# A change to a kernel

A Trainium2 kernel in raw Bass. Each change is traced through the code before it is run; then its result is given, and at the end why.

## The inputs

From the reference program:

~~~python
kernel_name = 'mk_seq_preln_d1_jaxref_r4_9ed6d1'
_drawn_inputs = setup_inputs
def setup_inputs(seed: int=0):
    np.random.seed(seed)
    _w = jnp.asarray
    def _L0_attn_setup():
        import jax, jax.numpy as jnp
        import numpy as np
        DIM = 256
        HEADS = 16
        DIM_HEAD = 64
        DIM_INNER = HEADS * DIM_HEAD
        def rms_norm(x, gamma):
            eps = 1e-12
            norm = jnp.maximum(jnp.linalg.norm(x, axis=-1, keepdims=True), eps)
            return x / norm * x.shape[-1] ** 0.5 * (gamma + 1.0)
        key = jax.random.key(seed)
        k1, k2, k3 = jax.random.split(key, 3)
        x = jax.random.normal(k1, (2, 512, DIM), dtype=jnp.float32)
        gamma = jnp.zeros((DIM,), dtype=jnp.float32)
        w_qkv = jax.random.normal(k2, (DIM, DIM_INNER * 3), dtype=jnp.float32) * DIM ** (-0.5)
        w_out = jax.random.normal(k3, (DIM_INNER, DIM), dtype=jnp.float32) * DIM_INNER ** (-0.5)
        return {'x': x, 'gamma': gamma, 'w_qkv': w_qkv, 'w_out': w_out}
    _L0_attn_in = _L0_attn_setup()
    def _L0_ffn_setup():
        import jax, jax.numpy as jnp
        import numpy as np
        NUM_EXPERTS = 8
        TOP_K = 2
        key = jax.random.key(seed)
        ks = jax.random.split(key, 4)
        B, S, H, F = (4, 1024, 256, 1024)
        x = jax.random.normal(ks[0], (B, S, H), dtype=jnp.float32)
        router_w = jax.random.normal(ks[1], (H, NUM_EXPERTS), dtype=jnp.float32) * 0.02
        w1 = jax.random.normal(ks[2], (H, F), dtype=jnp.float32) * 0.02
        b1 = jnp.zeros((F,), dtype=jnp.float32)
        w2 = jax.random.normal(ks[3], (F, H), dtype=jnp.float32) * 0.02
        b2 = jnp.zeros((H,), dtype=jnp.float32)
        return {'x': x, 'router_w': router_w, 'w1': w1, 'b1': b1, 'w2': w2, 'b2': b2}
    _L0_ffn_in = _L0_ffn_setup()
    _d = {'L0_attn_x': _L0_attn_in['x'], 'L0_attn_gamma': _L0_attn_in['gamma'], 'L0_attn_w_qkv': _L0_attn_in['w_qkv'], 'L0_attn_w_out': _L0_attn_in['w_out'], 'L0_ffn_router_w': _L0_ffn_in['router_w'], 'L0_ffn_w1': _L0_ffn_in['w1'], 'L0_ffn_b1': _L0_ffn_in['b1'], 'L0_ffn_w2': _L0_ffn_in['w2'], 'L0_ffn_b2': _L0_ffn_in['b2']}
    _x0 = _d['L0_attn_x']
    _d['L0_attn_x'] = jax.random.normal(jax.random.fold_in(jax.random.key(seed), 1), (8, 512, 256), dtype=_x0.dtype)
    del _x0
    return _d
def setup_inputs(seed=0):
    import zlib
    import numpy as np
    out = dict(_drawn_inputs(seed))
    spreads = {'L0_attn_gamma': (0.0, 0.416), 'L0_ffn_b1': (0.0, 0.1), 'L0_ffn_b2': (0.0, 0.1)}
    factors = {'L0_ffn_router_w': 8.0}
    for name, (base, spread) in spreads.items():
        noise = np.random.default_rng([zlib.crc32(name.encode()), seed]).standard_normal(out[name].shape)
        drawn = base * np.exp(spread * noise) if base else spread * noise
        out[name] = jnp.asarray(drawn.astype(out[name].dtype))
    for name, factor in factors.items():
        out[name] = (out[name] * factor).astype(out[name].dtype)
    return out
~~~

## The kernel

This version passes the check below. Parts that the changes do not touch are left out, as marked.

~~~python
from contextlib import ExitStack
import concourse.bass as bass
from concourse import mybir
F32 = mybir.dt.float32
F32R = mybir.dt.float32r
ALU = mybir.AluOpType
ACT = mybir.ActivationFunctionType
AX = mybir.AxisListType
P = 128
B, SEQ, D = 8, 512, 256
HEADS, DH = 16, 64
INNER = HEADS * DH
FF = 1024
EXPERTS = 8
TT = SEQ // P
KT = D // P
FT = FF // P
PAIRS = HEADS // 2
NPAIR = B * PAIRS
NHEAD = B * HEADS
NUNIT = 2 * NHEAD
SPB = 2 * HEADS
# ... lines 23 to 29 left out
SPLIT_STEP = 13
FIRST_STEP = -10
LAST_STEP = NUNIT // 2 + 1
STEPS = NUNIT // 2
# ... lines 34 to 39 stand in the diff
WARM = {FIRST_STEP: 12}
PS_SCORE = (0, 2)
# ... lines 42 to 48 left out
PS_LAST_OUT = (3, 1)
def odd_banks(step):
# ... lines 51 to 86 stand in the diff
    for part in range(2):
        task = ("out", NPAIR // 2 - 1, part)
        index[task] = len(index)
# ... lines 90 to 92 left out
def layer_kernel(nc, x, gamma_cols, w_qkv, w_out, router_w, w1, b1_cols, w2, b2_rows, ident, out):
    aux_at, aux_index, bank_of, last_out = plan_aux()
# ... lines 95 to 105 left out
    with ExitStack() as ctx:
        def sb(name, shape, dt, scope=ctx):
            return scope.enter_context(nc.sbuf_tensor(name, shape, dt))
        def sem(name):
            return ctx.enter_context(nc.semaphore(name))
        ps = ctx.enter_context(nc.psum_tensor("ps", [P, 8, 512], F32))
        wbig_parts = sb("wbig", [P, 2, KT * 3 * INNER], F32R)
        wbig = [wbig_parts[:, 0, :], wbig_parts[:, 1, :]]
        wqkv = [w[:, :].rearrange("p (k n) -> p k n", k=KT) for w in wbig]
# ... lines 115 to 133 left out
        xT = [sb("xT_hi", [P, KT, SEQ], F32R), sb("xT_lo", [P, KT, SEQ], F32R)]
        QL, QH, KH, KL = range(4)
# ... lines 136 to 138 left out
        NHALF = 3
        pT = [sb("pT_hi", [P, NHALF, 2 * TT, 2 * P], F32R), sb("pT_lo", [P, NHALF, 2 * TT, 2 * P], F32R)]
        att = ctx.enter_context(ExitStack())
        vbuf = sb("vbuf", [P, 2, TT, 4, 2 * DH], F32R, att)
# ... lines 143 to 148 left out
        negmax = sb("negmax", [P, 4, 2], F32, att)
# ... lines 150 to 158 left out
        def hidden(part, f):
            assert (STEPS - 2) % NHALF == 0
            place = 2 * (f % TT)
# ... lines 162 to 210 left out
        s_xlo = sem("later_input_lo")
        s_score = sem("scores_done")
        s_max = sem("rowmax_done")
        s_exp = sem("exp_done")
        s_inv = sem("rowinv_done")
        s_prob = sem("probabilities_normalised")
# ... lines 217 to 222 stand in the diff
        s_head = sem("pair_output_added")
        s_atthi = sem("attT_hi_done")
        s_att = sem("attT_done")
        s_auxfull = sem("aux_block_in_psum")
        s_auxhi = sem("aux_hi_done")
        s_aux = sem("aux_block_done")
        s_added = sem("output_block_added")
# ... lines 230 to 246 left out
        block = ctx.enter_context(nc.Block())
# ... lines 248 to 250 left out
        def aux_bank(block_no):
            return bank_of[block_no]
        def done_no(*task):
            return other_tasks.index(task) + 1
        def added_no(quarter, part):
            return out_tasks.index(("out", quarter, part)) + 1
# ... lines 257 to 279 left out
        nth_in_stage = [stage_of[:i].count(stage_of[i]) for i in range(N_CHUNKS)]
# ... lines 281 to 287 stand in the diff
        first_stage.append(xres[:, 0:2, :])
# ... lines 289 to 303 left out
        def wait_weight_split(eng, i):
            if i in POOL_CHUNKS:
                eng.wait_ge(s_wlo_pool, POOL_CHUNKS.index(i) + 1)
            else:
                eng.wait_ge(s_wlo, i + 1 - sum(j < i for j in POOL_CHUNKS))
        def load_weight(sp, i):
            if nth_in_stage[i]:
                wait_weight_split(sp, max(j for j in range(i) if stage_of[j] == stage_of[i]))
            elif stage_of[i] == 1:
                sp.wait_ge(s_auxfull, aux_index[("xt", KT - 1)] + 1)
# ... lines 314 to 318 left out
        def weight_slots(slot):
            return slot_of_chunks.get(slot, [])
        def ln_task(slot):
            if slot < FIRST_SLOT + SPB // 2:
                return (0, slot - FIRST_SLOT) if 0 <= slot - FIRST_SLOT < 9 else None
            b, rel = divmod(slot, SPB)
            return (b + 1, LN_SLOTS[rel]) if rel in LN_SLOTS and 0 <= b < B else None
        def split_step(step):
            b, rel = divmod(step, SPB_STEPS)
            return b + 1 if rel == SPLIT_STEP + (b == B - 1) and 0 <= b < B else None
# ... lines 329 to 336 stand in the diff
        def halves_of(pair):
            first = 2 * pair % NHALF
            return (slice(0, 3, 2), True) if first == 2 else (slice(first, first + 2), False)
        def pair_tokens(pair, tile):
            tile = (tile + 2) % TT if halves_of(pair)[1] else tile
            return slice(tile * P, (tile + 1) * P)
# ... lines 343 to 350 stand in the diff
        def even_tile(n):
            t, u = divmod(n, 2)
            return [p[:, t % NHALF, :, u * P:(u + 1) * P].rearrange("p a (r q) -> p a r q", r=2) for p in pT]
# ... lines 354 to 360 left out
        def _(sp):
# ... lines 362 to 373 left out
            def regroup(pair):
                if pair >= 1:
                    sp.wait_ge(s_att, pair)
                for h, dst in ((0, (att_hi_v, att_lo_v)), (1, (att_lo_v, att_hi_v))):
                    sp.wait_ge(s_halves, 2 * pair + h + 1)
                    for part in range(2):
                        sp.dma_start(dst[part][h * DH:(h + 1) * DH, :],
                                     halves_out[part * DH:(part + 1) * DH, h, :]).then_inc(s_merge, 16)
# ... lines 382 to 432 left out
            def spread_logits(c):
# ... lines 434 to 436 left out
                blocks = r_blocks[:, :, 0:2 * EXPERTS].rearrange("p (t g) e -> p g t e", t=TT)
                for g in range(P // QUAD):
                    sp.dma_start(r_parts[g * QUAD:(g + 1) * QUAD], blocks[:, g]).then_inc(s_frt, 16)
# ... lines 440 to 445 left out
            sp.wait_ge(s_pv, STEPS)
# ... lines 447 to 451 left out
            for c in range(B):
# ... lines 453 to 457 left out
                if c == 0:
                    sp.wait_ge(s_added, added_no(NPAIR // 2 - 1, 1))
# ... lines 460 to 470 left out
            sp.wait_ge(s_out[1], 32 * (B // 2) + 16)
# ... lines 472 to 481 stand in the diff
                if n == 0:
                    pe.wait_ge(s_auxhi, done_no("k", 0))
                    pe.wait_ge(s_q_first_hi, 1)
                elif tile == 0:
# ... lines 486 to 497 stand in the diff
                    if n == 0 and q_part == QL:
# ... lines 499 to 536 stand in the diff
                    for r in range(2):
                        rows = slice(r * DH, (r + 1) * DH)
                        ins = pe.transpose(ps[:, bank + r, a * DH:(a + 1) * DH],
                                           prob[rows, n % NPROB, a * P:(a + 1) * P], identity[rows, rows])
                        if a == 2 * TT - 1:
                            ins.then_inc(s_pt, 1)
            def weighted_values(pair):
                quad = pair // 2
                pe.wait_ge(s_aux, done_no("v", quad, 1))
                for h in range(2):
                    pe.wait_ge(s_ptlo, 2 * min(TT * pair + TT + h, NUNIT))
                    if pair == NPAIR - 1:
                        pe.wait_ge(s_added, added_no(NPAIR // 2 - 2, 1))
                    for part in range(2):
                        for k in range(TT):
                            ins = pe.matmul(ps[:, value_bank(pair, h), :], vbuf[:, quad % 2, k, pair % 2 * 2 + h, :],
# ... lines 553 to 558 stand in the diff
                    if (i, j) == (0, 0):
# ... lines 560 to 562 left out
                    for k in range(KT):
                        pe.wait_ge(s_xt_lo if j else s_xt_hi, KT * (halves_in - 1) + k + 1)
# ... lines 565 to 594 stand in the diff
                    pe.wait_ge(s_const, 16 * N_CONST)
                    for t in (2 * half, 2 * half + 1):
# ... lines 597 to 600 left out
                elif kind in "qk":
                    pair, = args
# ... lines 603 to 610 stand in the diff
                    elif pair == 0:
                        for half in range(2):
# ... lines 613 to 625 stand in the diff
                    if quad == 0:
                        pe.wait_ge(s_first_lo_pool, 3)
                    elif quad < PAIRS // 2:
# ... lines 629 to 634 left out
                elif kind == "out":
                    quarter, part = args
                    wait_weight_split(pe, 6 if quarter < 2 else 7)
                    if part == 0:
                        pe.wait_ge(s_att, 2 * quarter + 2)
# ... lines 640 to 644 left out
                ins.then_inc(s_auxfull, 1)
            def last_outs():
                pe.wait_ge(s_gelu, FT)
                pe.wait_ge(s_att, NPAIR)
                for block_no, _, _, _, part in last_out:
# ... lines 650 to 654 left out
                    ins.then_inc(s_auxfull, 1)
            def wait_x2_split(c):
                if c == 0:
                    pe.wait_ge(s_xlo, B)
                else:
                    pe.wait_ge(s_fxtlo, c)
            def route(c):
# ... lines 662 to 664 left out
                else:
                    pe.wait_ge(s_exp, 2 * NUNIT)
# ... lines 667 to 672 left out
            def up(c, f):
                n = c * FT + f
                if n == 0:
                    wait_x2_split(0)
                    wait_weight_split(pe, 9)
                    pe.wait_ge(s_exp, 2 * NUNIT - 2)
                if n >= 2:
                    pe.wait_ge(s_gelu, n - 1)
                if n == FT + 1:
                    pe.wait_ge(s_added, len(out_tasks))
# ... lines 683 to 686 left out
            def down(c, tile):
# ... lines 688 to 690 left out
                bank = ps[:, down_bank(c, tile), :]
# ... lines 692 to 707 left out
                    ins.then_inc(s_down, 1)
# ... lines 709 to 723 stand in the diff
                        scores(n)
# ... lines 725 to 732 stand in the diff
                if step == LAST_STEP:
                    up(0, tail + 1)
                if pair_at(step) is not None:
# ... lines 736 to 746 left out
            for c in range(B):
# ... lines 748 to 751 left out
                if c == 0:
                    wait_weight_split(pe, N_CHUNKS - 1)
                    pe.wait_ge(s_added, added_no(NPAIR // 2 - 2, 1))
                    pe.wait_ge(s_halves, STEPS)
# ... lines 756 to 764 left out
        def _(act):
            def aux_hi(block_no, place, kind, *args):
                if kind == "out":
                    return
                if (kind, *args) == ("q", 0):
                    act.wait_ge(s_q_first_full, 1)
                else:
                    act.wait_ge(s_auxfull, block_no + 1)
                bank = ps[:, aux_bank(block_no), :]
                if kind == "xt":
                    tokens = slice(args[0] * SEQ // 2, (args[0] + 1) * SEQ // 2)
# ... lines 776 to 780 left out
                elif kind == "q":
# ... lines 782 to 785 left out
                    if start:
# ... lines 787 to 789 left out
                        act.wait_ge(s_auxfull, block_no + 1)
# ... lines 791 to 794 left out
                elif kind == "v":
                    quad, part = args
                    if part == 0 and quad >= 2:
                        act.wait_ge(s_pv, 4 * (quad - 1))
# ... lines 799 to 806 left out
            def transposed_hi(n):
                t = n // 2
                act.wait_ge(s_pt, 2 * n + 2)
                if n % 2 == 0:
                    if t >= NHALF:
                        act.wait_ge(s_pv, 2 * ((t - NHALF) // 2) + 2)
                    act.activation(even_tile(n)[0], two_bank_blocks(tile_banks(n)), ACT.Copy).then_inc(s_pthi, 2)
                    return
                for r in range(2):
                    act.activation(odd_tiles(n)[r][0], bank_blocks(tile_banks(n) + r), ACT.Copy).then_inc(s_pthi, 1)
            def exp(n):
                act.wait_ge(s_max, n + 1)
                if n >= NPROB:
# ... lines 820 to 826 stand in the diff
                act.wait_ge(s_pv, 2 * pair + h + 1)
                if h == 0 and pair >= 1:
                    act.wait_ge(s_merge, 64 * pair)
                act.activation(halves_out[:, h, :], ps[:, value_bank(pair, h), :], ACT.Copy).then_inc(s_halves, 1)
            def gelu(n):
# ... lines 832 to 839 left out
            def split_weights(slot):
                for g in {FIRST_SLOT + 2: (0,), -7: (1,)}.get(slot, ()):
                    first_weights(g)
                for i in weight_slots(slot):
                    if i not in POOL_HI:
                        split_weight(i)
# ... lines 846 to 852 stand in the diff
                        exp(2)
# ... lines 854 to 859 stand in the diff
                    transposed_hi(2 * step - 3)
                if 0 <= 2 * step - 2 < NUNIT and step != 1:
                    transposed_hi(2 * step - 2)
                split_weights(2 * step)
                if step == LAST_STEP:
# ... lines 865 to 871 stand in the diff
                if pair_at(step) is not None and step < LAST_STEP:
                    copy_halves(pair_at(step), 0)
# ... lines 874 to 882 left out
            def router_exp(c):
                act.wait_ge(s_frs, c + 1)
                act.activation(r_exp[:, :, :], r_shift[:, :, :], ACT.Exp).then_inc(s_fre, 1)
# ... lines 886 to 897 left out
        def _(pool):
            pool.memset(halves[:, :], -0.5).then_inc(s_half, 1)
            pool.wait_ge(s_half, 1)
            def powers(n, tiles=slice(0, TT)):
                pool.wait_ge(s_var, n + 1)
                pool.tensor_tensor(ln_scale[:, tiles], ln_var[:, tiles], halves[:, tiles], ALU.pow).then_inc(s_pow, 1)
# ... lines 904 to 909 left out
            def hidden_hi(n):
                c, f = divmod(n, FT)
                pool.wait_ge(s_gelu, n + 1)
                if c == 0 and f in (0, TT):
                    pool.wait_ge(s_pv, 2 * NPAIR - 2 if f == 0 else 2 * NPAIR)
# ... lines 915 to 918 left out
            def split_weight(i):
                hi_part, lo_part = weight_chunk(i)[1]
                if i in POOL_HI:
                    wait_weight_loaded(pool, i)
                    if i >= 8:
                        pool.wait_ge(s_auxfull, aux_index[("qk"[i - 8], NPAIR - 1)] + 1)
                    times(hi_part, weight_stage(i), 1.0).then_inc(s_whi, 1)
                pool.wait_ge(s_whi, i + 1)
                pool.tensor_tensor(lo_part, weight_stage(i), hi_part, ALU.subtract).then_inc(s_wlo_pool, 1)
            def normalise_prob(n):
                pool.wait_ge(s_inv, n + 1)
                for j in range(2):
                    p = prob[:, n % NPROB, j * SEQ:(j + 1) * SEQ]
                    times(p, p, rowinv[:, n % 4, j:j + 1]).then_inc(s_prob, 1)
            def attention_out(pair):
                pool.wait_ge(s_merge, 64 * (pair + 1))
                pool.tensor_tensor(att_hi_v[:, :], att_hi_v[:, :], att_lo_v[:, :], ALU.add).then_inc(s_head, 1)
                pool.wait_ge(s_head, pair + 1)
                if pair >= NATT:
                    pool.wait_ge(s_auxfull, aux_index[("out", (pair - NATT) // 2, 1)] + 1)
                times(attT[0][:, pair % NATT, :], att_hi_v[:, :], 1.0).then_inc(s_atthi, 1)
                pool.wait_ge(s_atthi, pair + 1)
                pool.tensor_tensor(attT[1][:, pair % NATT, :], att_hi_v[:, :], attT[0][:, pair % NATT, :],
                                   ALU.subtract).then_inc(s_att, 1)
            def input_hi(m):
                pool.wait_ge(s_spread, N_SPREAD * m)
# ... lines 945 to 951 stand in the diff
                if 0 <= 2 * step - 1 < NUNIT:
                    normalise_prob(2 * step - 1)
                if pair_at(step - 2) is not None and step < STEPS:
                    attention_out(pair_at(step - 2))
                task = ln_task(2 * step - 1)
                if 2 * step - 1 == LAST_LN_SLOT + 1:
                    powers(B + 2)
                elif task == (0, 4):
# ... lines 960 to 963 left out
                    pool.wait_ge(s_xn_first, TT)
# ... lines 965 to 972 stand in the diff
                    input_hi(split_step(step))
                if 0 <= 2 * step < NUNIT:
# ... lines 975 to 992 left out
        def _(dve):
# ... lines 994 to 998 left out
            dve.memset(pT[0][:, 0, 0:2, :].bitcast(F32), 0.0).then_inc(s_warm, 1)
# ... lines 1000 to 1019 left out
            def aux_done(block_no, place, kind, *args):
                bank = ps[:, aux_bank(block_no), :]
                if kind == "out":
                    quarter, part = args
# ... lines 1024 to 1058 left out
                ins.then_inc(s_aux, 1)
# ... lines 1060 to 1065 left out
            def input_lo(m):
                for k in range(KT):
                    dve.wait_ge(s_xhi, KT * (m - 1) + k + 1)
                    ins = lo(by_group(xT[1])[:, k], xn_turned[:, k], by_group(xT[0])[:, k], gain[:, k:k + 1] if m < B else None)
                ins.then_inc(s_xlo, 1)
# ... lines 1071 to 1083 left out
            def transposed_lo(n):
                if n % 2 == 0:
                    hi_part, lo_part = even_tile(n)
                    dve.wait_ge(s_pthi, 2 * n + 2)
                    lo(lo_part, two_bank_blocks(tile_banks(n)), hi_part).then_inc(s_ptlo, 2)
                    return
                for r in range(2):
                    hi_part, lo_part = odd_tiles(n)[r]
                    dve.wait_ge(s_pthi, 2 * n + r + 1)
# ... lines 1093 to 1099 stand in the diff
                dve.reciprocal(rowinv[:, n % 4, :], rowsum[:, n % 4, :]).then_inc(s_inv, 1)
# ... lines 1101 to 1107 left out
            def slot_tasks(slot):
# ... lines 1109 to 1118 left out
                task = ln_task(slot)
                if task:
# ... lines 1121 to 1139 left out
                    elif step in (6, 8):
# ... lines 1141 to 1143 left out
                        for t in (step - 6, step - 5):
                            ins = normalise_by_block(t) if b else normalise(xn[:, t, :], xb[:, t, :], t)
                            if b == 0:
# ... lines 1147 to 1153 stand in the diff
                    row_max(2)
                    aux_done(*late_blocks(0)[0])
# ... lines 1156 to 1160 left out
                else:
# ... lines 1162 to 1176 left out
                        transposed_lo(2 * step - 2)
                    if step % 2 and 0 <= 2 * step + 1 < NUNIT:
# ... lines 1179 to 1192 stand in the diff
                    dve.wait_ge(s_frt, 16 * (P // QUAD) * c)
                dve.transpose(r_blocks[:, :, :].rearrange("p j e -> p (j e)"), ps[0:QUAD, PS_ROUTER, :])\
# ... lines 1195 to 1216 left out
            def base(c):
# ... lines 1218 to 1242 left out
            for c in range(B):
                first = len(HIDDEN_SLOTS) if c == 0 else 0
# ... lines 1245 to 1290 left out
    get = lambda name: np.asarray(inputs[name])
# ... lines 1292 to 1305 left out
    args = [nc.dram_tensor(k, v.shape, mybir.dt.from_np(v.dtype), kind="ExternalInput").ap()
            for k, v in arrays.items()]
# ... lines 1308 to 1311 left out
~~~

## The check

Each version is built for the chip and then run in the instruction-level simulator with its race detector on. The run must end, and the outputs must be finite and agree with the reference within bounds. A version can fail by a data race, a semaphore race, a deadlock, NaN or inf, wrong values, a read of memory that it has not written, or a refusal by the build. The simulator fills memory that was never written with NaN and refuses most reads of bytes that still belong to an earlier tile.

## Change 1, to the kernel above

~~~diff
--- before.py
+++ after.py
@@ -34,6 +34,10 @@
 SPB_STEPS = SPB // 2
 FIRST_SLOT = LN_SLOT - SPB
 LAST_SLOT = NUNIT + 3
+FIRST_CYCLE, LAST_CYCLE = 1, NPAIR - 2
+CYCLES = range(FIRST_CYCLE, LAST_CYCLE + 1)
+TERMS = ((0, 0), (1, 0), (0, 1))
+ROW_HALVES = (slice(0, DH), slice(DH, 2 * DH))
 UP_SLOT = NUNIT
 TAIL_UPS = 4
 QUAD = 32
@@ -51,36 +55,53 @@
     return PS_PT[0] if (step + 1) // 2 % 2 else PS_PT[1]
 def even_banks(step):
     return PS_PT[0] + PS_PT[1] - odd_banks(step)
+def in_turn(cycle, banks, turned):
+    return banks if cycle % 2 else turned
+def score_banks(n):
+    pair, tile = divmod(n, TT)
+    if pair not in CYCLES:
+        return PS_SCORE[n % 2]
+    return (in_turn(pair, 0, 2), in_turn(pair, 4, 6), in_turn(pair, 6, 4), in_turn(pair, 2, 0))[tile]
 def tile_banks(n):
-    return odd_banks((n + 3) // 2) if n % 2 else even_banks((n + 2) // 2)
+    pair, tile = divmod(n, TT)
+    cycle = pair + tile // 2
+    if cycle not in CYCLES:
+        return odd_banks((n + 3) // 2) if n % 2 else even_banks((n + 2) // 2)
+    return (in_turn(cycle, 0, 2), in_turn(cycle, 4, 6), in_turn(cycle, 6, 4), in_turn(cycle, 0, 2))[tile]
 def value_bank(pair, h):
+    if pair + 1 in CYCLES:
+        return in_turn(pair + 1, 6, 4) + h
     step = 2 * pair + 3
     return even_banks(step) if h else odd_banks(step) + 1
+def cycle_blocks(cycle):
+    query_key = in_turn(cycle, 2, 0)
+    blocks = [(query_key, "q", cycle + 1), (query_key + 1, "k", cycle + 1),
+              (in_turn(cycle, 4, 6), "v", (cycle + 1) // 2, (cycle + 1) % 2)]
+    if cycle >= 4:
+        blocks.append((in_turn(cycle, 5, 7), "out", (cycle - 4) // 2, cycle % 2))
+    return blocks
 def plan_aux():
     plan, index, bank_of = {}, {}, []
     for step in range(FIRST_STEP, LAST_STEP + 1):
+        if step // 2 in CYCLES:
+            for bank, *task in cycle_blocks(step // 2) if step % 2 == 0 else ():
+                index[tuple(task)] = len(index)
+                bank_of.append(bank)
+            continue
         blocks = []
         if step == -4:
             blocks += [(7, "xt", 0), (8, "xt", 1)]
         if step == -3:
             blocks += [(1, "k", 0), (9, "q", 0)]
         if step == 0:
-            blocks += [(5, "v", 0, 0), (6, "v", 0, 1)]
-        if step % 2 == 0 and step // 2 + 1 in range(1, NPAIR):
-            blocks += [(1, "q", step // 2 + 1), (3 if step else 4, "k", step // 2 + 1)]
-        if step % 4 == 3 and (step + 1) // 4 in range(1, NPAIR // 2):
-            blocks.append((1, "v", (step + 1) // 4, 0))
-        if step % 4 == 1 and step // 4 in range(1, NPAIR // 2):
-            blocks.append((1, "v", step // 4, 1))
-        for quarter in range(NPAIR // 2 - 1):
-            since = step - (4 * quarter + 8)
-            if quarter == NPAIR // 2 - 2 and since == 0:
-                blocks += [(1, "out", quarter, 0), (3, "out", quarter, 1)]
-            elif quarter < NPAIR // 2 - 2 and since in (0, 2):
-                blocks.append((2 if step < STEPS - 2 else 1, "out", quarter, since // 2))
+            blocks += [(1, "q", 1), (4, "k", 1), (5, "v", 0, 0), (6, "v", 0, 1)]
+        if step == STEPS - 2:
+            blocks.append((1, "out", NPAIR // 2 - 3, 1))
+        if step == STEPS:
+            blocks += [(1, "out", NPAIR // 2 - 2, 0), (3, "out", NPAIR // 2 - 2, 1)]
         for place, *task in sorted(blocks):
             index[tuple(task)] = len(index)
-            by_place = {1: odd_banks(step), 2: PS_SCORE[0], 3: odd_banks(step) + 1}
+            by_place = {1: odd_banks(step), 3: odd_banks(step) + 1}
             bank_of.append(PS_FIRST[tuple(task)] if tuple(task) in PS_FIRST else by_place[place])
             plan.setdefault(step, []).append((index[tuple(task)], place, *task))
     last_out = []
@@ -217,6 +238,8 @@
         s_pt = sem("probabilities_transposed")
         s_pthi = sem("pT_hi_done")
         s_ptlo = sem("pT_lo_done")
+        s_qk_first = sem("query_key_first_rows_done")
+        s_pv_first = sem("pv_first_rows_done")
         s_pv = sem("pv_done")
         s_halves = sem("halves_out_copied")
         s_merge = sem("halves_regrouped")
@@ -281,7 +304,7 @@
         loads_of = [KT] * 6 + [1] * (N_CHUNKS - 6)
         POOL_CHUNKS = (0, 1, 2, 3, 4, 5, 6, 7, 8, 9)
         POOL_HI = (1, 2, 3, 4, 5, 6, 7, 8, 9)
-        slot_of_chunks = {-4: [0], 1: [1], 3: [2], 5: [3], 7: [4], 11: [5], 15: [6], 19: [7]}
+        slot_of_chunks = {-4: [0], 1: [1], 3: [2], 5: [3], 9: [4], 13: [5], 17: [6], 21: [7]}
         slot_of_chunks.update({NUNIT - 7: [8], NUNIT - 2: [9]})
         HIDDEN_SLOTS = [UP_SLOT + 2, UP_SLOT + 3]
         first_stage = [v[:, :].rearrange("p (k c n) -> p k c n", k=KT, c=2) for v in (att_hi_v, att_lo_v)]
@@ -329,8 +352,6 @@
         def aux_of(step):
             blocks = aux_at.get(step, [])
             return [block for block in blocks if block[1] <= 3], [block for block in blocks if block[1] > 3]
-        def early_blocks(step):
-            return [block for block in aux_of(step)[0] if block[1:3] != (3, "k")]
         def pair_at(step):
             pair, odd = divmod(step - 3, 2)
             return pair if not odd and 0 <= pair < NPAIR else None
@@ -343,8 +364,14 @@
         def turned_blocks(step):
             return [block for block in aux_of(step)[1] if block[2] == "xt"]
         def late_blocks(step):
-            return [block for block in aux_at.get(step, [])
-                    if block[1:3] == (3, "k") or block[1] > 3 and block[2] != "xt"]
+            return [block for block in aux_of(step)[1] if block[2] != "xt"]
+        def cycle_task(kind, cycle):
+            task = next((task for _, *task in cycle_blocks(cycle) if task[0] == kind), None)
+            return task and (aux_index[tuple(task)], 0, *task)
+        def cycle_slots(cycle, half):
+            return range(4 * cycle + 2 * half, 4 * cycle + 2 * half + 2)
+        def cycle_input(cycle):
+            return cycle // (SPB // TT) + 1 if cycle % (SPB // TT) == SPLIT_STEP // 2 and cycle < LAST_CYCLE else None
         def odd_tiles(n):
             t, u = divmod(n, 2)
             return [[p[:, t % NHALF, :, u * P + r * DH:u * P + (r + 1) * DH] for p in pT] for r in range(2)]
@@ -472,10 +499,9 @@
         @block.tensor
         def _(pe):
             def products(dst, stationary, moving, first, last):
-                terms = [(0, 0), (1, 0), (0, 1)]
-                for n, (i, j) in enumerate(terms):
+                for n, (i, j) in enumerate(TERMS):
                     ins = pe.matmul(dst, stationary[i], moving[j], start=first and n == 0,
-                                    stop=last and n == len(terms) - 1)
+                                    stop=last and n == len(TERMS) - 1)
                 return ins
             def scores(n):
                 pair, tile = divmod(n, TT)
@@ -486,12 +512,23 @@
                     pe.wait_ge(s_aux, done_no("k", pair))
                 if n == 1:
                     pe.wait_ge(s_aux, done_no("q", 0))
-                if n >= 2:
+                if pair in CYCLES and n > TT:
+                    if tile == 0:
+                        pe.wait_ge(s_exp, 2 * (n - 1) + 2)
+                    elif tile == 1 and pair == FIRST_CYCLE:
+                        pe.wait_ge(s_ptlo, 2 * (n - TT) + 2)
+                    elif tile == 1:
+                        pe.wait_ge(s_halves, 2 * (pair - 2) + 2)
+                    elif tile == 2:
+                        pe.wait_ge(s_ptlo, 2 * (n - TT) + 2)
+                    else:
+                        pe.wait_ge(s_aux, done_no("k", pair + 1))
+                elif n == NUNIT - TT:
+                    pe.wait_ge(s_exp, 2 * (n - 1) + 2)
+                elif n == NUNIT - TT + 1:
+                    pe.wait_ge(s_ptlo, 2 * (n - 5) + 2)
+                elif n >= 2:
                     pe.wait_ge(s_exp, 2 * (n - 2) + 2)
-                if n % 2 == 0:
-                    for block in aux_of(n // 2 - 1)[0]:
-                        if block[1:3] == (2, "out"):
-                            pe.wait_ge(s_added, added_no(*block[3:]))
                 q0 = tile * P
                 part = nat[:, pair % 2]
                 for q_part, k_part in ((QH, KH), (QL, KH)):
@@ -499,38 +536,42 @@
                         pe.wait_ge(s_q_first, 1)
                     for h in range(2):
                         rows = slice(h * DH, (h + 1) * DH)
-                        pe.matmul(ps[:, PS_SCORE[n % 2] + h, :], part[rows, q_part, q0:q0 + P], part[rows, k_part, :],
+                        pe.matmul(ps[:, score_banks(n) + h, :], part[rows, q_part, q0:q0 + P], part[rows, k_part, :],
                                   start=q_part == QH, stop=False)
                 if n == 0:
                     pe.wait_ge(s_aux, done_no("k", 0))
                 for h in range(2):
                     rows = slice(h * DH, (h + 1) * DH)
-                    pe.matmul(ps[:, PS_SCORE[n % 2] + h, :], part[rows, QH, q0:q0 + P], part[rows, KL, :],
+                    pe.matmul(ps[:, score_banks(n) + h, :], part[rows, QH, q0:q0 + P], part[rows, KL, :],
                               start=False, stop=True).then_inc(s_score, 1)
             def transpose_prob(n):
                 bank = tile_banks(n)
-                step = (n + 3) // 2 if n % 2 else (n + 2) // 2
-                projected = [block[2:] for block in aux_of(step - 1)[0] if block[2] in "qkv"]
-                valued = pair_at(step - 1)
-                if step % 2:
-                    if n % 2 and n >= 3:
+                pair, tile = divmod(n, TT)
+                if n == 0:
+                    pass
+                elif n == 1:
+                    pe.wait_ge(s_aux, done_no("v", 0, 1))
+                elif pair + tile // 2 in CYCLES:
+                    if tile == 2 or tile == 0:
                         pe.wait_ge(s_ptlo, 2 * (n - 1) + 2)
-                    elif n >= 2:
-                        if projected:
-                            pe.wait_ge(s_aux, done_no(*projected[-1]))
-                        else:
-                            pe.wait_ge(s_ptlo, 2 * (n - 3) + 2)
-                        if step == STEPS - 1:
-                            pe.wait_ge(s_added, added_no(NPAIR // 2 - 3, 1))
+                    elif tile == 3:
+                        pe.wait_ge(s_exp, 2 * (TT * (pair + 1)) + 2)
+                    else:
+                        pe.wait_ge(s_aux, done_no(*cycle_task("v", pair)[2:]))
+                        if cycle_task("out", pair):
+                            pe.wait_ge(s_added, added_no(*cycle_task("out", pair)[3:]))
+                elif n == NUNIT - 6:
+                    pe.wait_ge(s_ptlo, 2 * (n - 1) + 2)
+                elif n == NUNIT - 5:
+                    pe.wait_ge(s_ptlo, 2 * (n - 1) + 2)
+                elif n == NUNIT - 4:
+                    pe.wait_ge(s_halves, 2 * (NPAIR - 3) + 2)
+                    pe.wait_ge(s_added, added_no(NPAIR // 2 - 3, 1))
+                elif n == NUNIT - 1:
+                    pe.wait_ge(s_ptlo, 2 * (n - 1) + 2)
                 else:
-                    if n == 1:
-                        pe.wait_ge(s_aux, done_no("v", 0, 1))
-                    elif n % 2 and projected:
-                        pe.wait_ge(s_aux, done_no(*projected[-1]))
-                    elif n >= 2:
-                        pe.wait_ge(s_ptlo, 2 * (n - 2) + 2)
-                    if valued is not None:
-                        pe.wait_ge(s_halves, 2 * valued + (1 if n % 2 else 2))
+                    pe.wait_ge(s_ptlo, 2 * (n - 2) + 2)
+                    pe.wait_ge(s_halves, 2 * (NPAIR - 2) + (1 if n % 2 else 2))
                 for a in range(2 * TT):
                     if a % TT == 0:
                         pe.wait_ge(s_prob, 2 * n + a // TT + 1)
@@ -553,6 +594,52 @@
                                             pT[part][:, halves_of(pair)[0], h * TT + k, :],
                                             start=part == 0 and k == 0, stop=part == 1 and k == TT - 1)
                     ins.then_inc(s_pv, 1)
+            def values_begin(pair):
+                pe.wait_ge(s_aux, done_no("v", pair // 2, 1))
+                pe.wait_ge(s_ptlo, 2 * (TT * pair + TT - 1) + 2)
+                pe.wait_ge(s_exp, 2 * (TT * (pair + 1) + 2) + 2)
+                values_half(pair, 0, s_pv_first)
+            def values_end(pair):
+                pe.wait_ge(s_pv_first, 2 * pair + 2)
+                values_half(pair, 1, s_pv)
+            def values_half(pair, phase, done):
+                for part in range(2):
+                    for k in range(TT):
+                        for r in range(2):
+                            h = r ^ phase
+                            ins = pe.matmul(ps[:, value_bank(pair, h), :],
+                                            vbuf[ROW_HALVES[r], pair // 2 % 2, k, pair % 2 * 2 + h, :],
+                                            pT[part][ROW_HALVES[r], halves_of(pair)[0], h * TT + k, :],
+                                            start=phase == 0 and part == 0 and k == 0,
+                                            stop=phase == 1 and part == 1 and k == TT - 1)
+                            if part == 1 and k == TT - 1:
+                                ins.then_inc(done, 1)
+            def query_key_begin(pair):
+                if pair == FIRST_CYCLE + 1:
+                    pe.wait_ge(s_exp, 2 * TT * FIRST_CYCLE)
+                else:
+                    pe.wait_ge(s_ptlo, 2 * (TT * (pair - 2)) + 2)
+                if pair % PAIRS == 0:
+                    pe.wait_ge(s_xlo, pair // PAIRS)
+                if pair in (2, 4, 6):
+                    wait_weight_split(pe, pair - 2)
+                query_key_half(pair, 0, s_qk_first)
+            def query_key_end(pair):
+                pe.wait_ge(s_qk_first, 2 * (pair - FIRST_CYCLE - 1) + 2)
+                query_key_half(pair, 1, s_auxfull)
+            def query_key_half(pair, phase, done):
+                banks = [aux_bank(aux_index[(kind, pair)]) for kind in "qk"]
+                for k in range(KT):
+                    for term, (i, j) in enumerate(TERMS):
+                        for r in range(2):
+                            what = r ^ phase
+                            base = what * INNER + pair % PAIRS * P
+                            ins = pe.matmul(ps[:, banks[what], :], wqkv[i][ROW_HALVES[r], k, base:base + P],
+                                            xT[j][ROW_HALVES[r], k, :],
+                                            start=phase == 0 and k == 0 and term == 0,
+                                            stop=phase == 1 and k == KT - 1 and term == len(TERMS) - 1)
+                            if k == KT - 1 and term == len(TERMS) - 1:
+                                ins.then_inc(done, 1)
             def first_product(dst, base, queries):
                 halves_in = 1 if queries.stop <= SEQ // 2 else 2
                 for i, j in ((0, 0), (0, 1), (1, 0)):
@@ -565,30 +652,18 @@
                         ins = pe.matmul(dst, wqkv[i][:, k, base:base + P], xT[j][:, k, queries],
                                         start=i + j == 0 and k == 0, stop=i == 1 and k == KT - 1)
                 return ins
-            def begin_keys(step, block_no, place, kind, pair):
-                pe.wait_ge(s_ptlo, 2 * (2 * step - 3) + 2)
-                base = INNER + pair % PAIRS * P
-                if pair in (2, 4, 6):
-                    wait_weight_split(pe, pair - 2)
-                products(ps[:, aux_bank(block_no), :], [w[:, 0, base:base + P] for w in wqkv],
-                         [v[:, 0, :] for v in xT], True, False)
-                pe.matmul(ps[:, aux_bank(block_no), :], wqkv[0][:, 1, base:base + P], xT[0][:, 1, :],
-                          start=False, stop=False)
             def aux(step, block_no, place, kind, *args):
                 tile = 2 * step - 3
-                begun = kind == "k" and any(block[2] == "out" for block in aux_of(step)[0])
                 same_bank = [task for task in other_tasks
                              if aux_index[task] < block_no and aux_bank(aux_index[task]) == aux_bank(block_no)]
-                if begun:
-                    pass
-                elif place == 2:
-                    pe.wait_ge(s_exp, 2 * (2 * step) + 1)
+                if step // 2 in CYCLES:
+                    pe.wait_ge(s_exp, 2 * (2 * step + 1) + (1 if kind == "v" else 2))
+                elif step == STEPS - 2:
+                    pe.wait_ge(s_halves, 2 * (NPAIR - 3) + 2)
                 elif place in (1, 3) and 0 <= tile < NUNIT:
                     pe.wait_ge(s_ptlo, 2 * tile + (1 if place == 1 else 2))
                 elif same_bank:
                     pe.wait_ge(s_aux, done_no(*same_bank[-1]))
-                if kind == "q" and args[0] % PAIRS == 0 and args[0]:
-                    pe.wait_ge(s_xlo, args[0] // PAIRS)
                 bank = ps[:, aux_bank(block_no), :]
                 if kind == "xt":
                     half, = args
@@ -603,8 +678,6 @@
                     base = (kind == "k") * INNER + pair % PAIRS * P
                     if pair == 1:
                         pe.wait_ge(s_first_lo_pool, 2)
-                    elif pair in (2, 4, 6):
-                        wait_weight_split(pe, pair - 2)
                     if pair == 0 and kind == "q":
                         first_product(ps[:, PS_Q_FIRST, 0:P], base, slice(0, P)).then_inc(s_q_first_full, 1)
                         ins = first_product(bank[:, P:], base, slice(P, SEQ))
@@ -613,13 +686,9 @@
                             tokens = slice(half * SEQ // 2, (half + 1) * SEQ // 2)
                             ins = first_product(bank[:, tokens], base, tokens)
                     else:
-                        if begun:
-                            pe.matmul(bank, wqkv[1][:, 1, base:base + P], xT[0][:, 1, :], start=False, stop=False)
-                            ins = pe.matmul(bank, wqkv[0][:, 1, base:base + P], xT[1][:, 1, :], start=False, stop=True)
-                        else:
-                            for k in range(KT):
-                                ins = products(bank, [w[:, k, base:base + P] for w in wqkv],
-                                               [v[:, k, :] for v in xT], k == 0, k == KT - 1)
+                        for k in range(KT):
+                            ins = products(bank, [w[:, k, base:base + P] for w in wqkv],
+                                           [v[:, k, :] for v in xT], k == 0, k == KT - 1)
                 elif kind == "v":
                     quad, part = args
                     base = 2 * INNER + quad % (PAIRS // 2) * 4 * DH
@@ -709,15 +778,40 @@
             def keep_warm(count):
                 for n in range(count):
                     pe.matmul(ps[:, PS_SCORE[1], :], pT[0][:, 0, 0, 0:P], pT[0][:, 0, 0:2, :], start=True, stop=True)
-            SCORE_TILES = {1: (4,), 2: (5,), STEPS - 1: (NUNIT - 1,)}
+            SCORE_TILES = {1: (4,), STEPS - 1: (NUNIT - 1,)}
+            def cycle(c):
+                if c == FIRST_CYCLE:
+                    transpose_prob(TT * c - 3)
+                else:
+                    values_end(c - 2)
+                    scores(TT * c)
+                transpose_prob(TT * c - 2)
+                query_key_begin(c + 1)
+                scores(TT * c + 1)
+                query_key_end(c + 1)
+                scores(TT * c + 2)
+                transpose_prob(TT * c - 1)
+                aux(2 * c, *cycle_task("v", c))
+                if cycle_task("out", c):
+                    aux(2 * c, *cycle_task("out", c))
+                scores(TT * c + 3)
+                transpose_prob(TT * c)
+                values_begin(c - 1)
+                transpose_prob(TT * c + 1)
+                if c == LAST_CYCLE:
+                    values_end(c - 1)
             pe.wait_ge(s_warm, 1)
             for step in range(FIRST_STEP, LAST_STEP + 1):
+                if step // 2 in CYCLES:
+                    if step % 2 == 0:
+                        cycle(step // 2)
+                    continue
                 keep_warm(WARM.get(step, 0))
                 first, rest = aux_of(step)
                 tail = 2 * step - UP_SLOT
                 if step == STEPS - 1:
                     scores(2 * step)
-                if 0 <= 2 * step - 3 < NUNIT:
+                if STEPS - 2 < step:
                     transpose_prob(2 * step - 3)
                 for n in SCORE_TILES.get(step, (2 * step, 2 * step + 1)):
                     if 0 <= n < NUNIT:
@@ -725,8 +819,6 @@
                 if 0 <= 2 * step - 2 < NUNIT and step != 1:
                     transpose_prob(2 * step - 2)
                 for block_of_aux in first:
-                    if block_of_aux[1:3] == (2, "out") and first[-1][2] == "k":
-                        begin_keys(step, *first[-1])
                     aux(step, *block_of_aux)
                 if 0 <= tail < TAIL_UPS:
                     up(0, tail)
@@ -820,7 +912,7 @@
                     act.wait_ge(s_pt, 2 * (n - NPROB) + 2)
                 for j in range(2):
                     act.activation(prob[:, n % NPROB, j * SEQ:(j + 1) * SEQ],
-                                   ps[:, PS_SCORE[n % 2] + j, :], ACT.Exp,
+                                   ps[:, score_banks(n) + j, :], ACT.Exp,
                                    bias=negmax[:, n % 4, j:j + 1], accum_out=rowsum[:, n % 4, j:j + 1])\
                         .then_inc(s_exp, 1)
             def copy_halves(pair, h):
@@ -846,7 +938,26 @@
             def split_weight(i):
                 wait_weight_loaded(act, i)
                 act.activation(weight_chunk(i)[1][0], weight_stage(i), ACT.Copy).then_inc(s_whi, 1)
+            def cycle(c):
+                transposed_hi(TT * c - 3)
+                if c > FIRST_CYCLE:
+                    copy_halves(c - 2, 0)
+                    copy_halves(c - 2, 1)
+                transposed_hi(TT * c - 2)
+                exp(TT * c)
+                exp(TT * c + 1)
+                aux_hi(*cycle_task("q", c))
+                aux_hi(*cycle_task("k", c))
+                transposed_hi(TT * c - 1)
+                exp(TT * c + 2)
+                aux_hi(*cycle_task("v", c))
+                transposed_hi(TT * c)
+                exp(TT * c + 3)
             for step in range(FIRST_STEP, LAST_STEP + 1):
+                if step // 2 in CYCLES:
+                    if step % 2 == 0:
+                        cycle(step // 2)
+                    continue
                 for block_of_aux in late_blocks(step - 1):
                     if step == 1 and block_of_aux[2:] == ("v", 0, 0):
                         transposed_hi(0)
@@ -854,6 +965,8 @@
                     aux_hi(*block_of_aux)
                 if step == 1:
                     exp(3)
+                if step == STEPS - 2:
+                    copy_halves(LAST_CYCLE - 1, 0)
                 if pair_at(step - 1) is not None:
                     copy_halves(pair_at(step - 1), 1)
                 if 0 <= 2 * step - 3 < NUNIT:
@@ -865,7 +978,7 @@
                     split_weight(10)
                 if 0 <= 2 * step < NUNIT and step != 1:
                     exp(2 * step)
-                for block_of_aux in early_blocks(step):
+                for block_of_aux in aux_of(step)[0]:
                     aux_hi(*block_of_aux)
                 if 0 <= 2 * step - UP_SLOT < TAIL_UPS:
                     gelu(2 * step - UP_SLOT)
@@ -945,7 +1058,30 @@
                 pool.wait_ge(s_auxfull, aux_index[("v", 4 * m - 1, 1)] + 1)
                 for k in range(KT):
                     times(by_group(xT[0])[:, k], xn_turned[:, k], gain[:, k:k + 1] if m < B else 1.0).then_inc(s_xhi, 1)
+            def cycle(c):
+                normalise_prob(TT * c - 1)
+                for slot in range(TT * (c - 1), TT * c):
+                    task = ln_task(slot)
+                    if task and task[0] and task[1] == 3:
+                        powers(task[0] + 1)
+                for slot in range(TT * c, TT * c + TT):
+                    for i in weight_slots(slot):
+                        if i < 8:
+                            split_weight(i)
+                normalise_prob(TT * c)
+                normalise_prob(TT * c + 1)
+                if cycle_input(c):
+                    input_hi(cycle_input(c))
+                if c > FIRST_CYCLE:
+                    attention_out(c - 2)
+                normalise_prob(TT * c + 2)
+                if c == LAST_CYCLE:
+                    split_weight(8)
             for step in range(FIRST_STEP, LAST_STEP + 1):
+                if step // 2 in CYCLES:
+                    if step % 2 == 0:
+                        cycle(step // 2)
+                    continue
                 if step == -4:
                     first_lo(1)
                     first_lo(2)
@@ -965,8 +1101,6 @@
                     first_lo(0)
                 elif task and task[0] and task[1] == 3:
                     powers(task[0] + 1)
-                if step == STEPS - 4:
-                    split_weight(8)
                 if step == STEPS - 2:
                     split_weight(9)
                 if split_step(step):
@@ -1093,7 +1227,7 @@
                     lo(lo_part, bank_blocks(tile_banks(n) + r), hi_part).then_inc(s_ptlo, 1)
             def row_max(n):
                 dve.wait_ge(s_score, 2 * n + 2)
-                dve.tensor_reduce(negmax[:, n % 4, :], ps[:, PS_SCORE[n % 2]:PS_SCORE[n % 2] + 2, :],
+                dve.tensor_reduce(negmax[:, n % 4, :], ps[:, score_banks(n):score_banks(n) + 2, :],
                                   AX.X, ALU.max, negate=True).then_inc(s_max, 1)
             def row_inverse(n):
                 dve.wait_ge(s_exp, 2 * n + 2)
@@ -1147,7 +1281,35 @@
                                 ins.then_inc(s_xn_first, 1)
                         if step == 8 and b >= 1:
                             ins.then_inc(s_xn, 1)
+            def cycle(c):
+                row_inverse(TT * c - 1)
+                transposed_lo(TT * c - 3)
+                row_max(TT * c)
+                for slot in cycle_slots(c, 0):
+                    slot_tasks(slot)
+                transposed_lo(TT * c - 2)
+                row_max(TT * c + 1)
+                row_inverse(TT * c)
+                row_max(TT * c + 2)
+                for slot in cycle_slots(c, 1):
+                    slot_tasks(slot)
+                row_inverse(TT * c + 1)
+                aux_done(*cycle_task("q", c))
+                aux_done(*cycle_task("k", c))
+                transposed_lo(TT * c - 1)
+                if cycle_task("out", c):
+                    aux_done(*cycle_task("out", c))
+                aux_done(*cycle_task("v", c))
+                row_max(TT * c + 3)
+                row_inverse(TT * c + 2)
+                transposed_lo(TT * c)
+                if cycle_input(c):
+                    input_lo(cycle_input(c))
             for step in range(FIRST_STEP, LAST_STEP + 2):
+                if step // 2 in CYCLES:
+                    if step % 2 == 0:
+                        cycle(step // 2)
+                    continue
                 if 0 <= 2 * step - 1 < NUNIT and step < STEPS - 1:
                     row_inverse(2 * step - 1)
                 if step == 1:
@@ -1179,14 +1341,12 @@
                         row_max(2 * step + 1)
                     if 0 <= 2 * step < NUNIT:
                         row_inverse(2 * step)
-                for block_of_aux in sorted(early_blocks(step), key=lambda block: block[1:3] != (2, "out")):
+                for block_of_aux in aux_of(step)[0]:
                     aux_done(*block_of_aux)
                 slot_tasks(2 * step)
                 slot_tasks(2 * step + 1)
                 for block_of_aux in turned_blocks(step):
                     aux_done(*block_of_aux)
-                if split_step(step) and split_step(step) < B:
-                    input_lo(split_step(step))
             def turn_logits(c):
                 dve.wait_ge(s_frm, c + 1)
                 if c >= 1:
~~~

### Trace

1. The diff, hunk by hunk.
- Constants: `FIRST_CYCLE = 1`, `LAST_CYCLE = NPAIR - 2 = 62`, `TERMS`, `ROW_HALVES` (0:64 and 64:128).
- `score_banks`, `tile_banks`, `value_bank`, `cycle_blocks`, `plan_aux`: a new PSUM bank map over 8 banks and new `s_auxfull` indices.
- Two new semaphores, `s_qk_first` and `s_pv_first`.
- `slot_of_chunks` moves chunks 4 to 7; new helpers `cycle_task`, `cycle_slots`, `cycle_input`.
- PE: `scores` and `transpose_prob` get new waits; `values_begin/end/half` and `query_key_begin/end/half` are new; `begin_keys` goes; `cycle(c)` replaces steps 2 to 125.
- ACT: `exp` takes `score_banks`; `cycle(c)` is added, plus `copy_halves(LAST_CYCLE - 1, 0)` at step 126.
- Pool and DVE: `cycle(c)`; `row_max` takes `score_banks`.

2. Bank map, odd cycle 1. `cycle_blocks(1)` gives q 2 in bank 2, k 2 in bank 3, v(1,0) in bank 4, no out block. Scores 4, 5, 6, 7 use banks 0-1, 4-5, 6-7, 2-3. Tiles 2, 3, 4, 5 give `in_turn(1, ...)` = 6, 4, 0 and 0 by position: n=2 has tile 2, cycle 1, banks 6-7; n=3 has tile 3, cycle 1, banks 0-1; n=4 has tile 0, cycle 1, banks 0-1; n=5 has tile 1, banks 4-5. `value_bank(0, h)` is 6 + h. All fit in eight banks.

3. Does PE hang in cycle 1? `transpose_prob(2)` needs `s_ptlo` 4, which `transposed_lo(1)` gives early in DVE's cycle. `query_key_begin(2)` needs `s_exp` 8, that is exp 0 to 3. `scores(5)` needs `s_ptlo` 4. `scores(6)` needs `s_ptlo` 6 from `transposed_lo(2)`, placed before DVE's `row_max(5)`. `transpose_prob(3)` needs `s_exp` 10, exp(4). `scores(7)` waits for `done_no("k", 2)`; ACT's `aux_hi` for q and k precedes `transposed_hi(3)`, and DVE's `aux_done` for them comes after `row_max(6)` and `row_inverse(5)`, both reachable. `transpose_prob(4)` needs `s_ptlo` 8 from `transposed_lo(3)`. `values_begin(0)` needs `s_exp` 14, exp(6). `transpose_prob(5)` needs v(1,0), whose `aux_done` stands before `row_max(7)`. No cycle of waits appears on these printed lines.

4. The new semaphores. `s_qk_first` rises by 2 in each cycle. `query_key_end(2)` waits for 2*(2-1-1)+2 = 2, and in cycle 62 pair 63 waits for 2*61+2 = 124 = 2*62. `s_pv_first`: pair 0 waits for 2, pair 61 for 124. Both counts fit. These waits also separate the two row tiles that add into one bank: in phase 0 row tile r writes bank r, in phase 1 bank r^1. The Trainium skill's PSUM page warns that two different row tiles must not write one bank at the same time; the waits between phases keep that.

5. Operand legality. `ROW_HALVES[r]` starts at partition 0 or 64, with K = 64, F32R operands and fp32 output of at most 512 columns. Those are legal array row positions, and each output lies in one bank. `start` is true only on each bank's first matmul of phase 0, so both phases add into one sum. Nothing here stops the build.

6. Which block completes first in `query_key_half`? In phase 1, `what = r ^ phase`: r = 0 gives what = 1 (k), r = 1 gives what = 0 (q). The last trip, k = 1, term = 2, issues
 - r = 0: the last matmul into the k bank (3 for pair 2), `ins.then_inc(done, 1)` on `s_auxfull`;
 - r = 1: the last matmul into the q bank (2), then the second increment.
`cycle_blocks` lists "q" before "k", so with X the q index, k has X + 1. Before the call `s_auxfull` stands at X; after k's last matmul it is X + 1; after q's it is X + 2.

7. What does ACT wait for before reading q? `aux_hi` does `act.wait_ge(s_auxfull, block_no + 1)`, with block_no = X: X + 1. That value arrives with the k matmul, while the last q matmul into bank 2 may still be writing. Lines 782-785 are left out. The later printed wait in this branch again uses `block_no + 1`, so repeats the same threshold. Preceding ACT work in `cycle(1)` is `exp(5)`, tied by `s_max` to scores(5), which PE issues before `query_key_end(2)`. It orders nothing after it. Whether a left-out line waits further cannot be seen, so a second place is checked.

8. `values_half(pair, 1, s_pv)`: on part = 1, k = 3, r = 0 gives h = 1, so h = 1's bank finishes first and makes `s_pv` 2*pair+1; r = 1, h = 0 finishes second and makes it 2*pair+2. The reader is fully printed: `act.wait_ge(s_pv, 2 * pair + h + 1)`, then for pair ≥ 1 the `s_merge` wait, then an activation reading `ps[:, value_bank(pair, h), :]`. In ACT's `cycle(2)`, `copy_halves(0, 0)` waits for `s_pv` 1. `value_bank(0, 0)` is bank 6. The increment that meets it belongs to the matmul into bank 7; the matmul with rows 64:128 into bank 6 comes after it in program order.

9. Does something else order that read? ACT's only item before it in `cycle(2)` is `transposed_hi(5)`, waiting for `s_pt` 12; `transpose_prob(5)` is issued in PE's cycle 1, before `values_end(0)`. The `s_merge` wait is skipped for pair 0, and for later pairs counts regrouping of earlier pairs. Could in-order matmul completion help? The Trainium skill's TensorE page says matmuls start and end in program order, so a wait on the last one covers earlier ones; here the wait is on the earlier one and says nothing about the later. The suspicion stands: a ScalarE read of bank 6 and a TensorE write of bank 6 are unordered. The PSUM page names an overlap of those two in one bank and quadrant as a collision.

10. Does the old order survive elsewhere? `weighted_values` runs h = 0, then h = 1, so the threshold h + 1 was right for it; pairs 62 and 63 still use it. Pairs 0 to 61 use the reversed order. `copy_halves(c - 2, 1)` waits for 2*pair+2 and is sound.

11. Other consumers: `aux_hi` for k waits for X + 2 and is sound. `scores(8)` in cycle 2 uses bank 2, guarded by `s_exp` 2*7+2 = 16, after exp(7) has read banks 2-3. That place closes.

12. Weighing: the build and the waits of the first cycle look sound. The order of increments in phase 1 is opposite to what the two ACT readers count. On the printed lines the q read in cycle 1 may be the first to meet it; the `copy_halves(0, 0)` read in cycle 2 is certain to lack an order on every schedule. The forecast is a data race on a PSUM bank.

Verdict before the run: it fails with a data race (chance of passing: 9 in 100).

### Result

The version failed with a data race.

~~~text
PsumBankConflict: PSUM bank conflict (core 0): Activation READ(ps) and the earlier PE WRITE(ps) both use PSUM bank 2, partitions 0-31, and nothing orders them: the earlier instruction is PE instruction #188 and engine Activation is only synchronized with PE instructions through #187.
Prior Instruction I-1109 :  PE Matmult out=[dt.float32@ps_set+1024:[[4096, 128], [1, 512]]] in=[dt.float32r@xT_lo_set+66048:[[1024, 64], [1, 512]], dt.float32r@wbig_set+789760:[[12288, 64], [1, 128]]] start_tensor_calc=False stop_tensor_calc=True tile_size=(64, 128) tile_position=(64, 0)  update:S[aux_block_in_psum]++1
Current Instruction I-14614 : ACT Activation wait:S[scores_done]>=8 out=[dt.float32r@nat_set+512:[[4096, 128], [1, 512]]] in=[dt.float32@ps_set+1024:[[4096, 128], [1, 512]], 0, 0.125, 0] func=ActivationFunctionType.Copy  update:S[aux_hi_done]++1
~~~

## Trying a fix

Steps 6 and 7 found this fault. The ordered #187 matches the k increment; #188 is I-1109, the row-64 matmul into q bank 2 that I-14614 reads. Both halves must finish block 0 first, as readers count, so step 8's `s_pv` slip is mended too.

~~~diff
--- before.py
+++ after.py
@@ -606,6 +606,6 @@
                 for part in range(2):
                     for k in range(TT):
-                        for r in range(2):
-                            h = r ^ phase
+                        for h in range(2):
+                            r = h ^ phase
                             ins = pe.matmul(ps[:, value_bank(pair, h), :],
                                             vbuf[ROW_HALVES[r], pair // 2 % 2, k, pair % 2 * 2 + h, :],
@@ -632,6 +632,6 @@
                 for k in range(KT):
                     for term, (i, j) in enumerate(TERMS):
-                        for r in range(2):
-                            what = r ^ phase
+                        for what in range(2):
+                            r = what ^ phase
                             base = what * INNER + pair % PAIRS * P
                             ins = pe.matmul(ps[:, banks[what], :], wqkv[i][ROW_HALVES[r], k, base:base + P],
~~~

Phase 0 is unchanged. In phase 1 the q bank and the h = 0 bank now finish first, so `block_no + 1` and `2 * pair + h + 1` cover their own last writes. Operands, totals and `start` and `stop` flags stay the same, and the phase waits still part the row tiles. The printed bank reuses and ring waits hold on recount. The remaining risk is a later fault in the new cycle or its hand-over to step 126, hidden until now. Chance of passing: 85 in 100.

The patched version passed the check.

The run confirms that finishing q and h = 0 first satisfies the readers' thresholds; the patched version was not run on a chip. It cures the fault, adds no wait and keeps both interleavings. The `values_half` hunk was not tested alone, so the run does not prove that it was needed. Raising the readers' thresholds in `aux_hi` and `copy_halves` is another place to mend.

## Why change 1 failed

The rule comes from the code and the message: a count covers only the matmuls up to the one that raised it. Before the change each projection ended in its own increment, in index order, and `weighted_values` ended h = 0 before h = 1.

A chip can be harmed: the Trainium skill's PSUM page reports an error and wrong read data when a TensorE write and a ScalarE read meet in one bank and quadrant, and the sum may be unfinished.

The trace in hindsight. The forecast was right. Steps 6 and 7 decided it. Step 7 left lines 782-785 open; the message shows that the reading activation waits on `scores_done`>=8, which does not cover the matmul.

One false number, step 2: "Tiles 2, 3, 4, 5 give `in_turn(1, ...)` = 6, 4, 0 and 0". The values are 6, 0, 0 and 4, as the same step's per-tile list then says.

The second fault, steps 8 to 10, is real by the printed code, though no run reported it; the patched version removes it by ending h = 0 first. No step examined Pool's `"qk"[i - 8]` wait.

To carry over. When a change interleaves two accumulations that raise one shared semaphore, list which bank's last matmul gives each increment, and compare this order with the threshold of every reader, including those on other engines that the change leaves untouched.
